# A change to a kernel

A Trainium2 kernel in raw Bass. Each change is traced through the code before it is run; then its result is given, and at the end why.

## The inputs

From the reference program:

~~~python
kernel_name = 'mk_vit_tower_d1_tok_img768_r4_0978e2'
~~~

The reference program's inputs, by name, type and shape:

~~~text
x: float32 [64, 3, 224, 224]
L0_tok_W: float32 [192, 768]
L0_tok_b: float32 [192]
L0_tok_class_token: float32 [1, 192]
L0_tok_pos_embed: float32 [197, 192]
L0_attn_w_qkv: float32 [192, 576]
L0_attn_w_proj: float32 [192, 192]
L0_attn_b_proj: float32 [192]
L0_ffn_router_w: float32 [8, 192]
L0_ffn_w1: float32 [8, 192, 768]
L0_ffn_b1: float32 [8, 768]
L0_ffn_w2: float32 [8, 768, 192]
L0_ffn_b2: float32 [8, 192]
~~~

## The kernel

This version passes the check below. Parts that the changes do not touch are left out, as marked.

~~~python
from contextlib import ExitStack
import numpy as np
import concourse.bass as bass
from concourse import mybir
F32 = mybir.dt.float32
F16 = mybir.dt.float16
BF16 = mybir.dt.bfloat16
U16 = mybir.dt.uint16
U32 = mybir.dt.uint32
I32 = mybir.dt.int32
ALU = mybir.AluOpType
ACT = mybir.ActivationFunctionType
AX = mybir.AxisListType
IMGS, CHANS, SIDE, NPATCH = 64, 3, 224, 14
PATCH = SIDE // NPATCH
SEQ = NPATCH * NPATCH + 1
D = 192
DIN = CHANS * PATCH * PATCH
KIN = DIN // 128
HEADS, DH = 12, 16
REACH = 6
WINDOWS, QUERIES, KEYS = 7, 30, 42
SLOTS = 8
TRIO, QUADS = 3, 4
VKEYS, VCOLS = TRIO * KEYS, HEADS * (DH + 1)
ROWS = 100
SPAN = 2 * ROWS
TILE_ROWS = (ROWS, SEQ - ROWS)
QUERY_WIDTH = QUERIES * (WINDOWS - 1) + 32
KEY_WIDTH = QUERIES * (WINDOWS - 1) + KEYS
assert WINDOWS * QUERIES >= SEQ and QUERIES + 2 * REACH <= KEYS and TRIO * QUADS == HEADS
EXPERTS, FF = 8, 768
MF = FF // 128
WS = 64.0
EPS = 1e-5
MASKED = -1e30
CHOSEN = 2
TOKENS = IMGS * SEQ
NUMBER_AT = 2 * D
WEIGHT_AT = NUMBER_AT + 2
PAYLOAD = WEIGHT_AT + 2 * EXPERTS
BATCH = 384
PARTS = BATCH // 128
REGION = TOKENS + BATCH
SPARE = EXPERTS * REGION
BATCHES = (CHOSEN * TOKENS + EXPERTS * (BATCH - 1)) // BATCH
HEAD = (BATCHES - 2) % 4
HEAD += 4 * (HEAD < 3)
THIRD_UP, THIRD_SHIFT = 171, 9
assert PARTS == 3 and all(n * THIRD_UP >> THIRD_SHIFT == n // 3 for n in range((TOKENS + BATCH) // 128 + 1))
STEPS, COUNTS_READ = 25, 13
PART_AT = (0, 5, 11, COUNTS_READ, STEPS)
STACK = [list(range(128)), list(range(128, 192)) + list(range(64)), list(range(64, 192))]
PRODUCTS = [(0, 0, 0), (1, 1, 0), (2, 2, 0), (0, 0, 1), (1, 1, 1)]
def need(eng, sem, value):
    if not isinstance(value, int) or value > 0:
        eng.wait_ge(sem, value)
def need_apart(eng, sem, value, met):
    eng.wait_ge(*met)
    eng.wait_ge(sem, value)
def pipeline(eng, body):
    for t in range(8):
        body(t, t % 4, t // 4)
    with eng.Fori(2, IMGS // 4) as p:
        for k in range(4):
            body(4 * p + k, k, p)
    for t in range(IMGS, IMGS + 8):
        body(t, t % 4, t // 4)
def runs(t, behind):
    return not isinstance(t, int) or behind <= t < IMGS + behind
def images(n):
    return min(n, IMGS) if isinstance(n, int) else n
def groups(t, k, p, behind):
    return 2 * p + (k - behind) // 2, (k - behind) % 2 == 0 and runs(t, behind)
EARLY = 7
def expert_loaded(t):
    if isinstance(t, int):
        if 1 <= t <= EARLY:
            return t - 1
        if IMGS <= t < IMGS + EXPERTS - EARLY:
            return t - IMGS + EARLY
    return None
def vit_tower(nc, xt, w_embed, bias_tab, pos, w_qk, w_v, w_p, b_p, router, w1, b1, w2, b2,
              ident, band, above, numbers, token_no, fill, region_at, out):
    sorted_dram = nc.dram_tensor("sorted_scratch", (SPARE + BATCH, PAYLOAD), U16).ap()
    with ExitStack() as ctx:
        def sb(name, shape, dt):
            return ctx.enter_context(nc.sbuf_tensor(name, shape, dt))
# ... lines 89 to 99 left out
def attention_part(nc, xt, w_embed, bias_tab, pos, w_qk, w_v, w_p, b_p, router, w1, w2, b1, ident, band,
                   above, token_no, region_at, numbers, fill, ident16, w1s, w2s, b1s, ones16,
                   batch_row, batch_expert, sorted_dram, out):
    v_handle = nc.dram_tensor("v_scratch", (4, KEY_WIDTH, VCOLS), F32)
    v_dram = v_handle.ap()
    with ExitStack() as ctx:
        def sb(name, shape, dt):
            return ctx.enter_context(nc.sbuf_tensor(name, shape, dt))
        def pb(name, shape, dt):
            return ctx.enter_context(nc.psum_tensor(name, shape, dt))
        def sem(name):
            return ctx.enter_context(nc.semaphore(name))
# ... lines 112 to 118 left out
        tab = sb("tab", [ROWS, 2, D], F32)
# ... lines 120 to 123 left out
        for name, cols in (("wqk", 2 * D), ("wv", D), ("wp", D), ("wr", EXPERTS)):
# ... lines 125 to 130 left out
        MAP = [1, BATCHES, EXPERTS]
        region_end = [sb(f"region_end{k}", [128, EXPERTS], F32) for k in range(2)]
        patches = [sb(f"patches{k}", [128, KIN, SPAN], F32) for k in range(2)]
        fill_rows = patches[0][:].rearrange("p a n -> p (a n)")[:, 0:PARTS * PAYLOAD // 2].bitcast(U16).rearrange("p (r c) -> p r c", r=PARTS)
        zero_rows = patches[1][:].rearrange("p a n -> p (a n)")[:, 0:PARTS * D]
        h1 = [sb(f"h1_{k}", [ROWS, 2, D], F32) for k in range(4)]
        st1 = sb("st1", [ROWS, 2, 6], F32)
        mv1 = sb("mv1", [ROWS, 2, 2], F32)
        rs1 = sb("rs1", [ROWS, 2], F32)
        xn1 = sb("xn1", [ROWS, 2, D], F32)
# ... lines 141 to 143 left out
        qk16 = [sb(f"qk16_{k}", [128, 2, 3, QUERY_WIDTH], F16) for k in range(2)]
        k_diag = sb("k_diag", [128, 2, HEADS, KEY_WIDTH], F16)
        v_rows = sb("v_rows", [ROWS, 2, HEADS, DH + 1], F32)
        v_diag = [sb(f"v_diag{k}", [VKEYS, WINDOWS, VCOLS], F32) for k in range(2)]
# ... lines 148 to 160 left out
        on = sb("on", [128, 2, D], F32)
# ... lines 162 to 166 left out
        rs2 = sb("rs2", [ROWS, 2], F32)
        xn2 = sb("xn2", [ROWS, 2, D], F32)
        xT2 = sb("xT2", [128, 2, 3, ROWS], F16)
        payload = sb("payload", [ROWS, 8, PAYLOAD], U16)
        T8 = [ROWS, 4, EXPERTS]
        logit = sb("logit", T8, F32)
        chosen = [sb(f"chosen{k}", T8, F32) for k in range(CHOSEN)]
        scaled = [sb(f"scaled{k}", T8, F32) for k in range(CHOSEN)]
        tmp = sb("tmp", T8, F32)
        marks = sb("marks", T8, F16)
        top, best, second, ratio = (sb(n, [ROWS, 4], F32) for n in ("top", "best", "second", "ratio"))
        place_f = sb("place_f", [ROWS, 4, CHOSEN], F32)
        place = [sb(f"place{k}", [ROWS, 4, CHOSEN], U32) for k in range(2)]
        near = pb("near", [128, 512], F32)
        token_bank = pb("token_bank", [128, 512], F32)
        far = pb("far", [128, 512], F32)
# ... lines 183 to 192 left out
        s = {n: sem(n) for n in names}
        s_patch = [sem(f"patches_in{k}") for k in range(2)]
        s_vin = [sem(f"v_in{k}") for k in range(2)]
        s_sent = [sem(f"sent{k}") for k in range(4)]
        SENT = 16 * 2 * CHOSEN
        KDMA, VDMA = 16 * HEADS, 16 * TRIO
        def slot(n, c):
            return 4 * n + c < WINDOWS
        block = ctx.enter_context(nc.Block())
        @block.sync
        def _(sp):
            for dst, src in ((we[:], w_embed), (tab[:], bias_tab), (post[:], pos)):
                sp.dma_start(dst, src).then_inc(s["first_in"], 16)
            sp.dma_start(patches[0][:], xt[0:1].rearrange("a p k n -> p (a k) n")).then_inc(s_patch[0], 16)
            for dst, src in ((identf[:], ident), (bandf, band),
                             (weights32["wqk"], w_qk), (weights32["wv"], w_v),
                             (weights32["wp"], w_p), (weights32["wr"], router), (above32, above), (tokens[:], token_no)):
                sp.dma_start(dst, src).then_inc(s["load_c"], 16)
            sp.dma_start(region_end[0][:], region_at).then_inc(s["load_c"], 16)
            sp.wait_ge(s["zero_mem"], 1)
# ... lines 213 to 215 left out
            after = REACH + SPAN
            sp.dma_start(v_dram[:, 0:REACH, :].rearrange("a r c -> r a c"), v_diag[0][0:REACH, 0:4, :]).then_inc(s["pad_set"], 16)
            sp.dma_start(v_dram[:, after:KEY_WIDTH, :].rearrange("a r c -> r a c"), v_diag[0][0:KEY_WIDTH - after, 0:4, :]).then_inc(s["pad_set"], 16)
            def body(t, k, p):
                g, a = t - 1, t - 2
                if runs(t, 0) and not (isinstance(t, int) and t == 0):
                    need(sp, s["embedded"], t - 1)
                    src = xt[t:t + 1] if isinstance(t, int) else xt[bass.ds(t, 1)]
                    sp.dma_start(patches[k % 2][:], src.rearrange("a p k n -> p (a k) n")).then_inc(s_patch[k % 2], 16)
                if runs(t, 2):
                    if runs(t, 3):
                        sp.wait_ge(s["max_set"], 2 * a)
                    else:
                        sp.wait_ge(s["qk_lo_set"], a + 1)
                    for h in range(HEADS):
                        chunk, at = (1, DH * h) if h < 8 else (2, 64 + DH * (h - 8))
                        to = DH * (h % 8)
                        sp.dma_start(k_diag[to:to + DH, :, h, REACH:REACH + SPAN],
                                     qk16[k % 2][at:at + DH, :, chunk, 0:SPAN]).then_inc(s["k_diag_set"], 16)
                    sp.wait_ge(s["v_out"], 16 * (a + 1))
                    if isinstance(t, int) and t == 2:
                        sp.wait_ge(s["pad_set"], 32)
                    for r in range(TRIO):
                        src = bass.AP(v_handle, ((k - 2) % 4 * KEY_WIDTH) * VCOLS + r * QUADS * (DH + 1),
                                      [[VCOLS, KEYS], [QUERIES * VCOLS, WINDOWS], [1, QUADS * (DH + 1)]])
                        cols = slice(r * QUADS * (DH + 1), (r + 1) * QUADS * (DH + 1))
                        sp.dma_start(v_diag[k % 2][r * KEYS:(r + 1) * KEYS, :, cols], src).then_inc(s_vin[k % 2], 16)
                if runs(t, 1):
                    sp.wait_ge(s["v_set"], g + 1)
                    sp.dma_start(v_dram[(k - 1) % 4, REACH:REACH + SPAN, :].rearrange("(n p) c -> p n c", n=2),
                                 v_rows[:].rearrange("p n h d -> p n (h d)")).then_inc(s["v_out"], 16)
                if isinstance(t, int) and t == EARLY - 1:
                    sp.dma_start(b1s[:], b1).then_inc(s["later_in"], 16)
                if isinstance(t, int) and t == IMGS + 2:
                    sp.wait_ge(s["embedded"], IMGS)
                    sp.dma_start(fill_rows, fill).then_inc(s["later_in"], 16)
                if isinstance(t, int) and t == IMGS + 3:
                    sp.wait_ge(s["split_lo"], EXPERTS)
                    sp.dma_start(number, numbers).then_inc(s["later_in"], 16)
                    sp.dma_start(base, region_at[0:1, :]).then_inc(s["later_in"], 16)
# ... lines 256 to 267 left out
        def _(pool):
            pool.memset(half_pow[:], -0.5)
            pool.memset(eps[:], EPS)
            pool.memset(bp32[:], 0.0)
            pool.memset(bp[:], 0.0).then_inc(s["zero_mem"], 1)
            pool.wait_ge(s["zero_mem"], 1)
            pool.memset(ones16[:], 1.0)
            pool.memset(carrier[:], 0.0).then_inc(s["carried"], 1)
            for e in range(EXPERTS):
                pool.memset(rank[:, e:e + 1], float(EXPERTS - e))
            for a in qk16:
                pool.memset(a[:], 0.0)
            for a in v_diag:
                pool.memset(a[:], 0.0)
            pool.memset(v_rows[:], WS)
            pool.memset(k_diag[:], 0.0).then_inc(s["zero_mem"], 1)
            def rsqrt(mv, rs, number, n_th):
                pool.wait_ge(s["aggr" + number], n_th)
                pool.tensor_tensor(mv[:, :, 1], mv[:, :, 1], eps[0:ROWS, :], ALU.add).then_inc(s["var" + number], 1)
                pool.wait_ge(s["var" + number], n_th)
                need(pool, s["normed" + number], n_th - 1)
                pool.tensor_tensor(rs[:], mv[:, :, 1], half_pow[0:ROWS, :], ALU.pow).then_inc(s["rstd" + number], 1)
            def body(t, k, p):
                f, c, d = t, t - 3, t - 4
                if runs(t, 4):
                    rsqrt(mv2, rs2, "2", d + 1)
                    pool.wait_ge(s["hi2"], d + 1)
                    dst = payload[:, 2 * k:2 * k + 2, :].bitcast(F16)
                    pool.tensor_tensor(dst[:, :, D:2 * D], xn2[:], dst[:, :, 0:D], ALU.subtract).then_inc(s["lo2"], 1)
                if isinstance(t, int) and t == IMGS + 2:
                    pool.wait_ge(s["embedded"], IMGS)
                    pool.memset(zero_rows, 0.0).then_inc(s["zero_mem"], 1)
                if runs(t, 0):
                    rsqrt(mv1, rs1, "1", f + 1)
                    pool.wait_ge(s["hi1"], f + 1)
                    need(pool, s["turned1"], f)
                    pool.tensor_tensor(xs1[:, :, D:], xn1[:], xs1[:, :, 0:D], ALU.subtract).then_inc(s["lo1"], 1)
                if runs(t, 3):
                    pool.wait_ge(s["o_hi_set"], c + 1)
                    need(pool, s["o_turned"], c)
                    pool.tensor_tensor(os_[:, :, D:], on[:], os_[:, :, 0:D], ALU.subtract).then_inc(s["o_lo_set"], 1)
                if runs(t, 7):
                    grp, gk = 2 * p + (k - 7) // 2, (k - 7) // 2 % 2
                    pool.wait_ge(s["step"], STEPS * (grp + 1))
                    pool.wait_ge(s["carried"], t - 6)
                    pool.tensor_tensor(carrier[:, 1:2], carrier[:, 0:1], carrier[:, 0:1], ALU.mult).then_inc(s["carried"], 1)
                    for n in range(2):
                        rows = TILE_ROWS[n]
                        for j in range(CHOSEN):
                            at = place[gk][0:rows, 2 * ((k - 7) % 2) + n, j:j + 1]
                            pool.indirect_dma_start(out=sorted_dram, out_offset=bass.IndirectOffsetOnAxis(ap=at, axis=0),
                                                    in_=payload[0:rows, 2 * ((k + 1) % 4) + n, :], in_offset=None).then_inc(s_sent[(k + 1) % 4], 16)
            pipeline(pool, body)
            for k in range(4):
                pool.wait_ge(s_sent[k], SENT * IMGS // 4)
        @block.scalar
        def _(act):
            act.wait_ge(s["load_c"], 16 * 9)
            act.copy(ident16[:], identf[:])
            act.copy(identb[:], identf[:])
            act.copy(above16[:], above32)
            act.copy(bandb[:], bandf).then_inc(s["setup2"], 1)
            for name, w in weights32.items():
                act.mul(weights16[name][0][:], w, WS).then_inc(s["weights"], 1)
# ... lines 332 to 334 left out
            def pieces(bank):
                return bank[:].bitcast(F16)[:, 0:6 * ROWS].rearrange("p (n c r) -> p n c r", n=2, c=3)
            def body(t, k, p):
# ... lines 338 to 368 left out
                if runs(t, 1):
# ... lines 370 to 374 left out
                    if isinstance(t, int) and t == 1:
                        act.wait_ge(s["zero_mem"], 2)
                    act.copy(v_rows[:, :, :, 0:DH], token_bank[0:ROWS, 0:2 * D].rearrange("p (n x e) -> p n x e", n=2, e=DH)).then_inc(s["v_set"], 1)
                if runs(t, 3):
                    need(act, s["pv_done"], c)
                    for n in range(2):
                        act.wait_ge(s["prob_turned"], 2 * c + n + 1)
                        act.copy(pT[:, n].rearrange("p m q -> p (m q)"), scores[0:VKEYS, n, :]).then_inc(s["p_set"], 1)
                if runs(t, 4):
                    act.wait_ge(s["h2_set"], d + 1)
                    for n in range(2):
                        at, rows = d * SEQ + ROWS * n, TILE_ROWS[n]
                        to = out[at:at + rows, :] if isinstance(at, int) else out[bass.ds(at, rows), :]
                        act.dma_start(to, h2[0:rows, n, :]).then_inc(s["h2_out"], 16)
                    act.wait_ge(s["normed2"], d + 1)
                    need(act, s_sent[k], SENT * (p - 1))
                    act.copy(payload[:, 2 * k:2 * k + 2, 0:D].bitcast(F16), xn2[:]).then_inc(s["hi2"], 1)
                if e is not None:
                    act.wait_ge(s["staged"], 32 * (e + 1))
                    act.mul(w1s[0][:, e], stage1[:], WS)
                    act.mul(w2s[0][:, e], stage2[:], WS).then_inc(s["split_hi"], 1)
                if runs(t, 0):
                    act.wait_ge(s["normed1"], f + 1)
                    need(act, s["turned1"], f)
                    act.copy(xs1[:, :, 0:D], xn1[:]).then_inc(s["hi1"], 1)
                grp, due = groups(t, k, p, 6)
                if due:
                    act.wait_ge(s["step"], STEPS * grp + PART_AT[1] + 2)
                    act.activation(ratio[:], second[:], ACT.Exp).then_inc(s["weighed"], 1)
                if runs(t, 3):
                    act.wait_ge(s["norm_done"], c + 1)
                    need(act, s["o_turned"], c)
                    act.copy(os_[:, :, 0:D], on[:]).then_inc(s["o_hi_set"], 1)
            pipeline(act, body)
            act.wait_ge(s["h2_out"], 32 * IMGS)
        @block.vector
        def _(dve):
# ... lines 412 to 414 left out
            def statistics(h, st, mv, number, n_th):
                need(dve, s["rstd" + number], n_th - 1)
                for n in range(2):
                    ins = dve.bn_stats(st[:, n, :], h[:, n, :])
                ins.then_inc(s["stats" + number], 1)
                need_apart(dve, s["stats" + number], n_th, (s["first_in"], 48))
                for n in range(2):
                    ins = dve.bn_aggr(mv[:, n, :], st[:, n, :])
                ins.then_inc(s["aggr" + number], 1)
            def normalise(h, mv, rs, xn, number, n_th):
                dve.wait_ge(s["rstd" + number], n_th)
                need(dve, s["lo" + number], n_th - 1)
                for n in range(2):
                    ins = dve.tensor_scalar(xn[:, n, :], h[:, n, :], mv[:, n, 0:1], rs[:, n:n + 1], ALU.subtract, ALU.mult)
                ins.then_inc(s["normed" + number], 1)
            def over_experts(x):
                return x[:].unsqueeze(2).to_broadcast(T8)
            def route_steps(grp, gk, part):
                count = [PART_AT[part]]
                def then(ins):
                    count[0] += 1
                    ins.then_inc(s["step"], 1)
                    dve.wait_ge(s["step"], STEPS * grp + count[0])
                def choose(j):
                    then(dve.tensor_reduce(best[:], tmp[:], AX.X, ALU.max))
                    then(dve.tensor_tensor(chosen[j][:], tmp[:], over_experts(best), ALU.is_equal))
                ranks = rank[:].unsqueeze(1).to_broadcast(T8)
                if part == 0:
                    dve.wait_ge(s["logit_set"], 2 * grp + 2)
                    then(dve.tensor_reduce(top[:], logit[:], AX.X, ALU.max))
                    then(dve.tensor_tensor(logit[:], logit[:], over_experts(top), ALU.subtract))
                    then(dve.scalar_tensor_tensor(out=tmp[:], in0=logit[:], scalar=0.0, in1=ranks, op0=ALU.is_ge, op1=ALU.mult))
                    choose(0)
                if part == 1:
                    then(dve.scalar_tensor_tensor(out=logit[:], in0=chosen[0][:], scalar=MASKED, in1=logit[:], op0=ALU.mult, op1=ALU.add))
                    then(dve.tensor_reduce(second[:], logit[:], AX.X, ALU.max))
                    then(dve.tensor_tensor(tmp[:], logit[:], over_experts(second), ALU.is_ge))
                    then(dve.tensor_tensor(tmp[:], tmp[:], ranks, ALU.mult))
                    choose(1)
                    dve.tensor_tensor(marks[:], chosen[0][:], chosen[1][:], ALU.add).then_inc(s["marks_set"], 1)
                if part == 2:
                    dve.wait_ge(s["counted"], grp + 1)
                    old, new = region_end[gk], region_end[1 - gk]
                    then(dve.tensor_tensor(tmp[:], counts[:, 0:4, :], old[0:ROWS, :].unsqueeze(1).to_broadcast(T8), ALU.add))
                    then(dve.tensor_tensor(new[0:ROWS, :], counts[:, 4, :], old[0:ROWS, :], ALU.add))
                if part == 3:
                    for j in range(CHOSEN):
                        then(dve.tensor_tensor(scaled[j][:], chosen[j][:], tmp[:], ALU.mult))
                        then(dve.tensor_reduce(place_f[:, :, j], scaled[j][:], AX.X, ALU.add))
                    then(dve.tensor_scalar(place[gk][:], place_f[:], 0.0, None, ALU.add))
                    dve.wait_ge(s["weighed"], grp + 1)
                    then(dve.tensor_scalar(best[:], ratio[:], 1.0, None, ALU.add))
                    then(dve.reciprocal(best[:], best[:]))
                    then(dve.tensor_tensor(ratio[:], ratio[:], best[:], ALU.mult))
                    for j, share in enumerate((best, ratio)):
                        then(dve.scalar_tensor_tensor(out=scaled[j][:], in0=chosen[j][:], scalar=1.0 / WS, in1=over_experts(share),
                                                      op0=ALU.mult, op1=ALU.mult))
                    mine = payload[:, 4 * gk:4 * gk + 4, :]
                    then(dve.tensor_tensor(mine[:, :, WEIGHT_AT:PAYLOAD].bitcast(F32), scaled[0][:], scaled[1][:], ALU.add))
                    img = tokens[:, 2 * grp:2 * grp + 2, :] if isinstance(grp, int) else tokens[:, bass.ds(2 * grp, 2), :]
                    then(dve.tensor_scalar(mine[:, :, NUMBER_AT:WEIGHT_AT].bitcast(U32).rearrange("p (i n) c -> p i (n c)", i=2),
                                           img, 0.0, None, ALU.add))
                assert count[0] == PART_AT[part + 1], count[0]
            def body(t, k, p):
                f, g, a, c, d, b = (t - n for n in range(6))
                grp, due = groups(t, k, p, 7)
                if due:
                    route_steps(grp, (k - 7) // 2 % 2, 2)
                    route_steps(grp, (k - 7) // 2 % 2, 3)
                if runs(t, 1):
                    dve.wait_ge(s["qk_hi_set"], g + 1)
                    dve.tensor_tensor(qk16[(k - 1) % 2][:, 1, :, 0:SPAN], qk[:, 0:3, 0:SPAN], qk16[(k - 1) % 2][:, 0, :, 0:SPAN],
                                      ALU.subtract).then_inc(s["qk_lo_set"], 1)
                if runs(t, 4):
                    dve.wait_ge(s["proj_done"], d + 1)
                    need(dve, s["h2_out"], 32 * d)
                    dve.scalar_tensor_tensor(out=h2[:].rearrange("p n c -> p (n c)"), in0=far[0:ROWS, 0:2 * D], scalar=1.0 / WS,
                                             in1=h1[k][:].rearrange("p n c -> p (n c)"), op0=ALU.mult, op1=ALU.add).then_inc(s["h2_set"], 1)
                    dve.wait_ge(s["h2_set"], d + 1)
                    statistics(h2, st2, mv2, "2", d + 1)
                grp, due = groups(t, k, p, 6)
                if due:
                    route_steps(grp, (k - 6) // 2 % 2, 0)
                if runs(t, 4):
                    normalise(h2, mv2, rs2, xn2, "2", d + 1)
                if runs(t, 0):
                    dve.wait_ge(s["embedded"], f + 1)
                    dve.tensor_tensor(h1[k][:], near[0:ROWS, 0:2 * D].rearrange("p (n c) -> p n c", n=2), tab[:],
                                      ALU.add).then_inc(s["h1_set"], 1)
                    dve.wait_ge(s["h1_set"], f + 1)
                    statistics(h1[k], st1, mv1, "1", f + 1)
                grp, due = groups(t, k, p, 6)
                if due:
                    route_steps(grp, (k - 6) // 2 % 2, 1)
                if runs(t, 0):
                    normalise(h1[k], mv1, rs1, xn1, "1", f + 1)
                if isinstance(t, int) and t == 0:
                    for n, name in enumerate(weights32):
                        dve.wait_ge(s["weights"], n + 1)
# ... lines 514 to 517 left out
                    dve.scalar_tensor_tensor(out=bp[32:33, :], in0=bp32[32:33, :], scalar=WS, in1=bp[32:33, :],
                                             op0=ALU.mult, op1=ALU.subtract).then_inc(s["setup2"], 1)
                if runs(t, 3):
                    dve.wait_ge(s["pv_done"], c + 1)
                    o = mixed[:, 0:2 * VCOLS].rearrange("p (n h e) -> p n h e", n=2, h=HEADS)
                    dve.reciprocal(rden[:], o[:, :, :, DH]).then_inc(s["den_set"], 1)
                    dve.wait_ge(s["den_set"], c + 1)
                    need(dve, s["o_lo_set"], c)
# ... lines 526 to 549 left out
            def then(ins):
                steps[0] += 1
                ins.then_inc(s["table_step"], 1)
                dve.wait_ge(s["table_step"], steps[0])
# ... lines 554 to 577 left out
        def _(pe):
            def turn(src, dst, place):
                rows = src.shape[0]
                for n in range(2):
                    for c in range(3):
                        at = place(n, c)
                        ins = pe.transpose(dst[:, at:at + rows], src[:, n, 128 * c:128 * c + 128], ident16[0:rows, 0:rows])
                return ins
            def body(t, k, p):
# ... lines 587 to 594 left out
                def embed(n, part):
                    for x in part:
                        ins = pe.matmul(near[0:ROWS, n * D:n * D + D], patches[k % 2][:, x, n * ROWS:n * ROWS + ROWS],
                                        we[:, x, :], start=(x == 0), stop=(x == KIN - 1))
                    return ins
# ... lines 600 to 613 left out
                if runs(t, 1):
                    pe.wait_ge(s["lo1"], g + 1)
                    need(pe, s["v_set"], g)
                    turn(xs1, token_bank[:].bitcast(F16), lambda n, c: (3 * n + c) * ROWS).then_inc(s["turned1"], 1)
                if runs(t, 4):
                    pe.wait_ge(s["o_lo_set"], d + 1)
                    need(pe, s["h2_set"], d)
                    turn(os_, far[:].bitcast(F16), lambda n, c: (2 * c + n) * 128).then_inc(s["o_turned"], 1)
                if runs(t, 0):
                    embed(0, range(4, KIN))
                if runs(t, 5):
# ... lines 625 to 627 left out
                    else:
                        pe.wait_ge(s["v_set"], IMGS)
                        pe.wait_ge(s["xT2_set"], b)
                    slot_of = 2 * ((k - 5) % 4)
                    turn(payload[:, slot_of:slot_of + 2, :].bitcast(F16), token_bank[:].bitcast(F16), lambda n, c: (3 * n + c) * ROWS)\
                        .then_inc(s["turned2"], 1)
                if runs(t, 1):
# ... lines 635 to 641 left out
                if runs(t, 5):
# ... lines 643 to 645 left out
                    else:
                        pe.wait_ge(s["h2_set"], IMGS)
                    for n in range(2):
                        for j, (x, w, half) in enumerate(PRODUCTS):
# ... lines 650 to 675 left out
                if runs(t, 0):
                    embed(1, range(KIN)).then_inc(s["embedded"], 1)
                if runs(t, 3):
                    pe.wait_ge(s["p_set"], 2 * (c + 1))
                    pe.wait_ge(s_vin[(k - 3) % 2], VDMA * ((k - 3) // 2 + 1 + 2 * p))
                    need(pe, s["norm_done"], c)
                    if counted:
                        pe.wait_ge(s["step"], STEPS * grp + COUNTS_READ)
                    for n in range(2):
                        for m in range(QUADS):
# ... lines 686 to 692 left out
                if runs(t, 2):
                    pe.wait_ge(s["k_diag_set"], KDMA * (a + 1))
                    for n in range(2):
                        pe.matmul(scores[:, n, 0:HEADS * KEYS].rearrange("p (h c) -> p h c", c=KEYS), identb[:],
# ... lines 697 to 709 left out
def batch_pipeline(eng, body):
    for u in range(HEAD):
        body(u, u % 4, u // 4)
    with eng.Fori(0, (BATCHES - 2 - HEAD) // 4) as p:
        for k in range(HEAD, HEAD + 4):
            body(4 * p + k, k % 4, p + k // 4)
    for u in range(BATCHES - 2, BATCHES):
        body(u, u % 4, u // 4)
def experts_part(nc, sorted_dram, batch_row, batch_expert, ident16, w1s, w2s, b1s, b2, out):
    with ExitStack() as ctx:
        def sb(name, shape, dt):
            return ctx.enter_context(nc.sbuf_tensor(name, shape, dt))
        def pb(name, shape, dt):
            return ctx.enter_context(nc.psum_tensor(name, shape, dt))
        def sem(name):
            return ctx.enter_context(nc.semaphore(name))
        rows = [sb(f"rows{k}", [128, PARTS, PAYLOAD], U16) for k in range(4)]
# ... lines 727 to 742 left out
        s_sent = [sem(f"e_sent{k}") for k in range(2)]
        SENT = 16 * PARTS
        block = ctx.enter_context(nc.Block())
        def last(u, back=0):
            return isinstance(u, int) and u >= BATCHES - 1 - back
        def rows_in(eng, k, p):
            eng.wait_ge(s_rows[k], 16 * (p + 1))
        def expert_of(eng, u):
            at = batch_expert[0:1, u:u + 1] if isinstance(u, int) else batch_expert[0:1, bass.ds(u, 1)]
            return eng.value_load(at, min_val=0, max_val=EXPERTS - 1)
        @block.sync
        def _(sp):
            def load(u, k):
                at = batch_row[0:1, u:u + 1] if isinstance(u, int) else batch_row[0:1, bass.ds(u, 1)]
                row = sp.value_load(at, min_val=0, max_val=SPARE)
                sp.dma_start(rows[k][:], sorted_dram[bass.ds(row, BATCH), :].rearrange("(p r) c -> p r c", r=PARTS))\
                  .then_inc(s_rows[k], 16)
            load(0, 0)
            load(1, 1)
            sp.dma_start(b2s[:], b2.to_broadcast([128, EXPERTS, D])).then_inc(s["b2_in"], 16)
            def body(u, k, p):
                if not last(u, 1):
                    need(sp, s["turned"], u - 1)
                    need(sp, s["meta_set"], u - 1)
                    load(u + 2, (k + 2) % 4)
            batch_pipeline(sp, body)
        @block.gpsimd
        def _(pool):
            pool.memset(carrier[:], 0.0).then_inc(s["memory"], 1)
            pool.wait_ge(s["memory"], 1)
            def body(u, k, p):
                pool.wait_ge(s["y_set"], u + 1)
                need(pool, s_sent[1 - k % 2], SENT * (2 * p + (k + 1) // 2))
                need(pool, s["carried"], u)
                pool.tensor_tensor(carrier[:, 1:2], carrier[:, 0:1], carrier[:, 0:1], ALU.mult).then_inc(s["carried"], 1)
                for n in range(PARTS):
                    pool.indirect_dma_start(out=out, out_offset=bass.IndirectOffsetOnAxis(ap=token[k][:, n:n + 1], axis=0),
                                            in_=y[k % 2][:, n, :], in_offset=None, compute_op=ALU.add).then_inc(s_sent[k % 2], 16)
            batch_pipeline(pool, body)
            for k in range(2):
                pool.wait_ge(s_sent[k], SENT * ((BATCHES + 1 - k) // 2))
        @block.scalar
        def _(act):
            def take(u, k):
                act.wait_ge(s["turned"], u + 1)
                need(act, s["up_done"], MF * (u - 1))
                act.copy(xT[k % 2][:].rearrange("p n c r -> p (n c r)"), turned[:].rearrange("p b n -> p (b n)").bitcast(F16)[:, 0:3 * BATCH])\
                   .then_inc(s["xT_set"], 1)
            def gelu(u, k):
                act.wait_ge(s["meta_set"], u + 1)
                for m in range(MF):
                    act.wait_ge(s["up_done"], MF * u + m + 1)
                    need(act, s["lo_done"], MF // 2 * (u - 1) + m // 2 + 1)
                    act.activation(act_out[:, m, :], up[m % 3][:], ACT.Gelu, bias=bias[k % 2][:, m:m + 1], scale=1.0 / WS)\
                       .then_inc(s["gelu_done"], 1)
            take(0, 0)
            take(1, 1)
            gelu(0, 0)
            def body(u, k, p):
                if not last(u, 1):
                    take(u + 2, k + 2)
                if not last(u):
                    gelu(u + 1, k + 1)
            batch_pipeline(act, body)
        @block.vector
        def _(dve):
            def meta(u, k, p):
                e = expert_of(dve, u)
                rows_in(dve, k, p)
                need(dve, s["gelu_done"], MF * (u - 1))
                dve.tensor_scalar(bias[k % 2][:], b1s[:, bass.ds(e, 1), :].rearrange("p a m -> p (a m)"), 0.0, None, ALU.add)
                dve.tensor_scalar(bias2[k][:], b2s[:, bass.ds(e, 1), :].rearrange("p a d -> p (a d)"), WS, None, ALU.mult)
                dve.tensor_scalar(weight[k][:], rows[k][:, :, WEIGHT_AT:PAYLOAD].bitcast(F32)[:, :, bass.ds(e, 1)].rearrange("p n a -> p (n a)"),
                                  0.0, None, ALU.add)
                dve.tensor_copy(token[k][:], rows[k][:, :, NUMBER_AT:WEIGHT_AT].bitcast(U32).rearrange("p n a -> p (n a)"))\
                   .then_inc(s["meta_set"], 1)
            def split(u, k):
                for j in range(MF // 2):
                    m = slice(2 * j, 2 * j + 2)
                    dve.wait_ge(s["gelu_done"], MF * u + 2 * j + 2)
                    need(dve, s["down_done"], u - 1)
                    dve.tensor_copy(g_hi[k % 2][:, m, :], act_out[:, m, :]).then_inc(s["hi_done"], 1)
                    dve.wait_ge(s["hi_done"], MF // 2 * u + j + 1)
                    dve.tensor_tensor(g_lo[k % 2][:, m, :], act_out[:, m, :], g_hi[k % 2][:, m, :], ALU.subtract).then_inc(s["lo_done"], 1)
            dve.wait_ge(s["b2_in"], 16)
            meta(0, 0, 0)
            meta(1, 1, 0)
            split(0, 0)
            def body(u, k, p):
                if not last(u):
                    split(u + 1, k + 1)
                need(dve, s_sent[k % 2], SENT * (2 * p + k // 2))
                if not last(u, 1):
                    meta(u + 2, (k + 2) % 4, p + (k + 2) // 4)
                dve.wait_ge(s["down_done"], u + 1)
                wide = [128, PARTS, D]
                dst = y[k % 2][:]
                dve.tensor_tensor(dst, down[:, :, 0:D], bias2[k][:].unsqueeze(1).to_broadcast(wide), ALU.add).then_inc(s["biased"], 1)
                dve.wait_ge(s["biased"], u + 1)
                dve.tensor_tensor(dst, dst, weight[k][:].unsqueeze(2).to_broadcast(wide), ALU.mult).then_inc(s["y_set"], 1)
            batch_pipeline(dve, body)
        @block.tensor
        def _(pe):
            def turn(u, k, p):
                rows_in(pe, k, p)
                need(pe, s["xT_set"], u)
                for n in range(PARTS):
                    for c in range(3):
                        bank, at = (3 * n + c) // 8, (3 * n + c) % 8 * 128
                        ins = pe.transpose(turned[:, bank, :].bitcast(F16)[:, at:at + 128], rows[k][:, n, 128 * c:128 * c + 128].bitcast(F16), ident16[:])
                ins.then_inc(s["turned"], 1)
            def up_product(u, k, e):
                pe.wait_ge(s["xT_set"], u + 1)
                for m in range(MF):
                    need(pe, s["gelu_done"], MF * u + m - 2)
                    for j, (c, w, h) in enumerate(PRODUCTS):
                        ins = pe.matmul(up[m % 3][:], w1s[h][:, bass.ds(e, 1), w, 128 * m:128 * m + 128].rearrange("p a c -> p (a c)"),
                                        xT[k % 2][:, :, c, :], start=(j == 0), stop=(j == len(PRODUCTS) - 1))
                    ins.then_inc(s["up_done"], 1)
            def down_product(u, k, e):
                pe.wait_ge(s["lo_done"], MF // 2 * (u + 1))
                need(pe, s["biased"], u)
                for n in range(PARTS):
                    dst = down[:, n, 0:D]
                    cols = slice(128 * n, 128 * n + 128)
                    for m in range(MF):
                        high, low = (w2s[h][:, bass.ds(e, 1), m, :] for h in range(2))
                        pe.matmul(dst, g_hi[k % 2][:, m, cols], high, start=(m == 0), stop=False)
                        pe.matmul(dst, g_hi[k % 2][:, m, cols], low, start=False, stop=False)
                        ins = pe.matmul(dst, g_lo[k % 2][:, m, cols], high, start=False, stop=(m == MF - 1))
                ins.then_inc(s["down_done"], 1)
            turn(0, 0, 0)
            turn(1, 1, 0)
            up_product(0, 0, expert_of(pe, 0))
            def body(u, k, p):
                if not last(u, 1):
                    turn(u + 2, (k + 2) % 4, p + (k + 2) // 4)
                if not last(u):
                    up_product(u + 1, k + 1, expert_of(pe, u + 1))
                down_product(u, k, expert_of(pe, u))
            batch_pipeline(pe, body)
# ... lines 884 to 886 left out
    patches = np.asarray(x).reshape(IMGS, CHANS, NPATCH, PATCH, NPATCH, PATCH).transpose(0, 1, 3, 5, 2, 4)
    patches = patches.reshape(IMGS, KIN, 128, SEQ - 1).transpose(0, 2, 1, 3)
    xt = np.zeros((IMGS, 128, KIN, SPAN), f)
    xt[..., 1:SEQ] = patches
    def two_tiles(a):
        a = np.concatenate([a, np.zeros((SPAN - SEQ, D), f)])
        return np.ascontiguousarray(a.reshape(2, ROWS, D).transpose(1, 0, 2))
    def stacked(w):
        return np.ascontiguousarray(np.asarray(w)[np.array(STACK)].transpose(1, 0, 2))
# ... lines 896 to 931 left out
def kernel(**inputs):
# ... lines 933 to 936 left out
    for name, a in lay_out(**inputs).items():
        a = np.ascontiguousarray(a)
        arrays[f"in_{name}"] = a
        args[name] = nc.dram_tensor(f"in_{name}", a.shape, mybir.dt.from_np(a.dtype), kind="ExternalInput").ap()
    args["out"] = nc.dram_tensor("out_0", (TOKENS + BATCH, D), F32, kind="ExternalOutput").ap()
# ... lines 942 to 945 left out
~~~

## The check

Each version is built for the chip and then run in the instruction-level simulator with its race detector on. The run must end, and the outputs must be finite and agree with the reference within bounds. A version can fail by a data race, a semaphore race, a deadlock, NaN or inf, wrong values, a read of memory that it has not written, or a refusal by the build. The simulator fills memory that was never written with NaN and refuses most reads of bytes that still belong to an earlier tile.

## Change 1, to the kernel above

~~~diff
--- before.py
+++ after.py
@@ -19,6 +19,7 @@
 KIN = DIN // 128
 HEADS, DH = 12, 16
 REACH = 6
+RING = 8
 WINDOWS, QUERIES, KEYS = 7, 30, 42
 SLOTS = 8
 TRIO, QUADS = 3, 4
@@ -59,19 +60,19 @@
     eng.wait_ge(*met)
     eng.wait_ge(sem, value)
 def pipeline(eng, body):
-    for t in range(8):
-        body(t, t % 4, t // 4)
-    with eng.Fori(2, IMGS // 4) as p:
-        for k in range(4):
-            body(4 * p + k, k, p)
-    for t in range(IMGS, IMGS + 8):
-        body(t, t % 4, t // 4)
+    for t in range(2 * RING):
+        body(t, t % RING, t // RING)
+    with eng.Fori(2, IMGS // RING) as p:
+        for k in range(RING):
+            body(RING * p + k, k, p)
+    for t in range(IMGS, IMGS + RING):
+        body(t, t % RING, t // RING)
 def runs(t, behind):
     return not isinstance(t, int) or behind <= t < IMGS + behind
 def images(n):
     return min(n, IMGS) if isinstance(n, int) else n
 def groups(t, k, p, behind):
-    return 2 * p + (k - behind) // 2, (k - behind) % 2 == 0 and runs(t, behind)
+    return RING // 2 * p + (k - behind) // 2, (k - behind) % 2 == 0 and runs(t, behind)
 EARLY = 7
 def expert_loaded(t):
     if isinstance(t, int):
@@ -167,7 +168,7 @@
         rs2 = sb("rs2", [ROWS, 2], F32)
         xn2 = sb("xn2", [ROWS, 2, D], F32)
         xT2 = sb("xT2", [128, 2, 3, ROWS], F16)
-        payload = sb("payload", [ROWS, 8, PAYLOAD], U16)
+        payload = sb("payload", [ROWS, 2 * RING, PAYLOAD], U16)
         T8 = [ROWS, 4, EXPERTS]
         logit = sb("logit", T8, F32)
         chosen = [sb(f"chosen{k}", T8, F32) for k in range(CHOSEN)]
@@ -193,7 +194,7 @@
         s = {n: sem(n) for n in names}
         s_patch = [sem(f"patches_in{k}") for k in range(2)]
         s_vin = [sem(f"v_in{k}") for k in range(2)]
-        s_sent = [sem(f"sent{k}") for k in range(4)]
+        s_sent = [sem(f"sent{k}") for k in range(RING)]
         SENT = 16 * 2 * CHOSEN
         KDMA, VDMA = 16 * HEADS, 16 * TRIO
         def slot(n, c):
@@ -217,13 +218,9 @@
             sp.dma_start(v_dram[:, 0:REACH, :].rearrange("a r c -> r a c"), v_diag[0][0:REACH, 0:4, :]).then_inc(s["pad_set"], 16)
             sp.dma_start(v_dram[:, after:KEY_WIDTH, :].rearrange("a r c -> r a c"), v_diag[0][0:KEY_WIDTH - after, 0:4, :]).then_inc(s["pad_set"], 16)
             def body(t, k, p):
-                g, a = t - 1, t - 2
-                if runs(t, 0) and not (isinstance(t, int) and t == 0):
-                    need(sp, s["embedded"], t - 1)
-                    src = xt[t:t + 1] if isinstance(t, int) else xt[bass.ds(t, 1)]
-                    sp.dma_start(patches[k % 2][:], src.rearrange("a p k n -> p (a k) n")).then_inc(s_patch[k % 2], 16)
-                if runs(t, 2):
-                    if runs(t, 3):
+                g, a = t - 2, t - 3
+                if runs(t, 3):
+                    if runs(t, 4):
                         sp.wait_ge(s["max_set"], 2 * a)
                     else:
                         sp.wait_ge(s["qk_lo_set"], a + 1)
@@ -231,18 +228,22 @@
                         chunk, at = (1, DH * h) if h < 8 else (2, 64 + DH * (h - 8))
                         to = DH * (h % 8)
                         sp.dma_start(k_diag[to:to + DH, :, h, REACH:REACH + SPAN],
-                                     qk16[k % 2][at:at + DH, :, chunk, 0:SPAN]).then_inc(s["k_diag_set"], 16)
+                                     qk16[(k - 3) % 2][at:at + DH, :, chunk, 0:SPAN]).then_inc(s["k_diag_set"], 16)
                     sp.wait_ge(s["v_out"], 16 * (a + 1))
-                    if isinstance(t, int) and t == 2:
+                    if isinstance(t, int) and t == 3:
                         sp.wait_ge(s["pad_set"], 32)
                     for r in range(TRIO):
-                        src = bass.AP(v_handle, ((k - 2) % 4 * KEY_WIDTH) * VCOLS + r * QUADS * (DH + 1),
+                        src = bass.AP(v_handle, ((k - 3) % 4 * KEY_WIDTH) * VCOLS + r * QUADS * (DH + 1),
                                       [[VCOLS, KEYS], [QUERIES * VCOLS, WINDOWS], [1, QUADS * (DH + 1)]])
                         cols = slice(r * QUADS * (DH + 1), (r + 1) * QUADS * (DH + 1))
-                        sp.dma_start(v_diag[k % 2][r * KEYS:(r + 1) * KEYS, :, cols], src).then_inc(s_vin[k % 2], 16)
-                if runs(t, 1):
+                        sp.dma_start(v_diag[(k - 3) % 2][r * KEYS:(r + 1) * KEYS, :, cols], src).then_inc(s_vin[(k - 3) % 2], 16)
+                if runs(t, 0) and not (isinstance(t, int) and t == 0):
+                    need(sp, s["embedded"], t - 1)
+                    src = xt[t:t + 1] if isinstance(t, int) else xt[bass.ds(t, 1)]
+                    sp.dma_start(patches[k % 2][:], src.rearrange("a p k n -> p (a k) n")).then_inc(s_patch[k % 2], 16)
+                if runs(t, 2):
                     sp.wait_ge(s["v_set"], g + 1)
-                    sp.dma_start(v_dram[(k - 1) % 4, REACH:REACH + SPAN, :].rearrange("(n p) c -> p n c", n=2),
+                    sp.dma_start(v_dram[(k - 2) % 4, REACH:REACH + SPAN, :].rearrange("(n p) c -> p n c", n=2),
                                  v_rows[:].rearrange("p n h d -> p n (h d)")).then_inc(s["v_out"], 16)
                 if isinstance(t, int) and t == EARLY - 1:
                     sp.dma_start(b1s[:], b1).then_inc(s["later_in"], 16)
@@ -291,14 +292,17 @@
                 f, c, d = t, t - 3, t - 4
                 if runs(t, 4):
                     rsqrt(mv2, rs2, "2", d + 1)
+                if runs(t, 0):
+                    rsqrt(mv1, rs1, "1", f + 1)
+                if runs(t, 4):
                     pool.wait_ge(s["hi2"], d + 1)
-                    dst = payload[:, 2 * k:2 * k + 2, :].bitcast(F16)
+                    at = 2 * ((k - 4) % RING)
+                    dst = payload[:, at:at + 2, :].bitcast(F16)
                     pool.tensor_tensor(dst[:, :, D:2 * D], xn2[:], dst[:, :, 0:D], ALU.subtract).then_inc(s["lo2"], 1)
                 if isinstance(t, int) and t == IMGS + 2:
                     pool.wait_ge(s["embedded"], IMGS)
                     pool.memset(zero_rows, 0.0).then_inc(s["zero_mem"], 1)
                 if runs(t, 0):
-                    rsqrt(mv1, rs1, "1", f + 1)
                     pool.wait_ge(s["hi1"], f + 1)
                     need(pool, s["turned1"], f)
                     pool.tensor_tensor(xs1[:, :, D:], xn1[:], xs1[:, :, 0:D], ALU.subtract).then_inc(s["lo1"], 1)
@@ -307,7 +311,7 @@
                     need(pool, s["o_turned"], c)
                     pool.tensor_tensor(os_[:, :, D:], on[:], os_[:, :, 0:D], ALU.subtract).then_inc(s["o_lo_set"], 1)
                 if runs(t, 7):
-                    grp, gk = 2 * p + (k - 7) // 2, (k - 7) // 2 % 2
+                    grp, gk = 4 * p + (k - 7) // 2, (k - 7) // 2 % 2
                     pool.wait_ge(s["step"], STEPS * (grp + 1))
                     pool.wait_ge(s["carried"], t - 6)
                     pool.tensor_tensor(carrier[:, 1:2], carrier[:, 0:1], carrier[:, 0:1], ALU.mult).then_inc(s["carried"], 1)
@@ -316,10 +320,10 @@
                         for j in range(CHOSEN):
                             at = place[gk][0:rows, 2 * ((k - 7) % 2) + n, j:j + 1]
                             pool.indirect_dma_start(out=sorted_dram, out_offset=bass.IndirectOffsetOnAxis(ap=at, axis=0),
-                                                    in_=payload[0:rows, 2 * ((k + 1) % 4) + n, :], in_offset=None).then_inc(s_sent[(k + 1) % 4], 16)
+                                                    in_=payload[0:rows, 2 * ((k - 7) % RING) + n, :], in_offset=None).then_inc(s_sent[(k - 7) % RING], 16)
             pipeline(pool, body)
-            for k in range(4):
-                pool.wait_ge(s_sent[k], SENT * IMGS // 4)
+            for k in range(RING):
+                pool.wait_ge(s_sent[k], SENT * IMGS // RING)
         @block.scalar
         def _(act):
             act.wait_ge(s["load_c"], 16 * 9)
@@ -387,8 +391,9 @@
                         to = out[at:at + rows, :] if isinstance(at, int) else out[bass.ds(at, rows), :]
                         act.dma_start(to, h2[0:rows, n, :]).then_inc(s["h2_out"], 16)
                     act.wait_ge(s["normed2"], d + 1)
-                    need(act, s_sent[k], SENT * (p - 1))
-                    act.copy(payload[:, 2 * k:2 * k + 2, 0:D].bitcast(F16), xn2[:]).then_inc(s["hi2"], 1)
+                    need(act, s_sent[(k - 4) % RING], SENT * (p + (k - 4) // RING))
+                    at = 2 * ((k - 4) % RING)
+                    act.copy(payload[:, at:at + 2, 0:D].bitcast(F16), xn2[:]).then_inc(s["hi2"], 1)
                 if e is not None:
                     act.wait_ge(s["staged"], 32 * (e + 1))
                     act.mul(w1s[0][:, e], stage1[:], WS)
@@ -429,7 +434,8 @@
                 ins.then_inc(s["normed" + number], 1)
             def over_experts(x):
                 return x[:].unsqueeze(2).to_broadcast(T8)
-            def route_steps(grp, gk, part):
+            def route_steps(grp, pair, part):
+                gk, ring = pair % 2, pair % (RING // 2)
                 count = [PART_AT[part]]
                 def then(ins):
                     count[0] += 1
@@ -469,7 +475,7 @@
                     for j, share in enumerate((best, ratio)):
                         then(dve.scalar_tensor_tensor(out=scaled[j][:], in0=chosen[j][:], scalar=1.0 / WS, in1=over_experts(share),
                                                       op0=ALU.mult, op1=ALU.mult))
-                    mine = payload[:, 4 * gk:4 * gk + 4, :]
+                    mine = payload[:, 4 * ring:4 * ring + 4, :]
                     then(dve.tensor_tensor(mine[:, :, WEIGHT_AT:PAYLOAD].bitcast(F32), scaled[0][:], scaled[1][:], ALU.add))
                     img = tokens[:, 2 * grp:2 * grp + 2, :] if isinstance(grp, int) else tokens[:, bass.ds(2 * grp, 2), :]
                     then(dve.tensor_scalar(mine[:, :, NUMBER_AT:WEIGHT_AT].bitcast(U32).rearrange("p (i n) c -> p i (n c)", i=2),
@@ -479,8 +485,8 @@
                 f, g, a, c, d, b = (t - n for n in range(6))
                 grp, due = groups(t, k, p, 7)
                 if due:
-                    route_steps(grp, (k - 7) // 2 % 2, 2)
-                    route_steps(grp, (k - 7) // 2 % 2, 3)
+                    route_steps(grp, (k - 7) // 2, 2)
+                    route_steps(grp, (k - 7) // 2, 3)
                 if runs(t, 1):
                     dve.wait_ge(s["qk_hi_set"], g + 1)
                     dve.tensor_tensor(qk16[(k - 1) % 2][:, 1, :, 0:SPAN], qk[:, 0:3, 0:SPAN], qk16[(k - 1) % 2][:, 0, :, 0:SPAN],
@@ -489,25 +495,25 @@
                     dve.wait_ge(s["proj_done"], d + 1)
                     need(dve, s["h2_out"], 32 * d)
                     dve.scalar_tensor_tensor(out=h2[:].rearrange("p n c -> p (n c)"), in0=far[0:ROWS, 0:2 * D], scalar=1.0 / WS,
-                                             in1=h1[k][:].rearrange("p n c -> p (n c)"), op0=ALU.mult, op1=ALU.add).then_inc(s["h2_set"], 1)
+                                             in1=h1[k % 4][:].rearrange("p n c -> p (n c)"), op0=ALU.mult, op1=ALU.add).then_inc(s["h2_set"], 1)
                     dve.wait_ge(s["h2_set"], d + 1)
                     statistics(h2, st2, mv2, "2", d + 1)
                 grp, due = groups(t, k, p, 6)
                 if due:
-                    route_steps(grp, (k - 6) // 2 % 2, 0)
+                    route_steps(grp, (k - 6) // 2, 0)
+                if runs(t, 0):
+                    dve.wait_ge(s["embedded"], f + 1)
+                    dve.tensor_tensor(h1[k % 4][:], near[0:ROWS, 0:2 * D].rearrange("p (n c) -> p n c", n=2), tab[:],
+                                      ALU.add).then_inc(s["h1_set"], 1)
+                    dve.wait_ge(s["h1_set"], f + 1)
+                    statistics(h1[k % 4], st1, mv1, "1", f + 1)
                 if runs(t, 4):
                     normalise(h2, mv2, rs2, xn2, "2", d + 1)
-                if runs(t, 0):
-                    dve.wait_ge(s["embedded"], f + 1)
-                    dve.tensor_tensor(h1[k][:], near[0:ROWS, 0:2 * D].rearrange("p (n c) -> p n c", n=2), tab[:],
-                                      ALU.add).then_inc(s["h1_set"], 1)
-                    dve.wait_ge(s["h1_set"], f + 1)
-                    statistics(h1[k], st1, mv1, "1", f + 1)
                 grp, due = groups(t, k, p, 6)
                 if due:
-                    route_steps(grp, (k - 6) // 2 % 2, 1)
+                    route_steps(grp, (k - 6) // 2, 1)
                 if runs(t, 0):
-                    normalise(h1[k], mv1, rs1, xn1, "1", f + 1)
+                    normalise(h1[k % 4], mv1, rs1, xn1, "1", f + 1)
                 if isinstance(t, int) and t == 0:
                     for n, name in enumerate(weights32):
                         dve.wait_ge(s["weights"], n + 1)
@@ -628,7 +634,7 @@
                     else:
                         pe.wait_ge(s["v_set"], IMGS)
                         pe.wait_ge(s["xT2_set"], b)
-                    slot_of = 2 * ((k - 5) % 4)
+                    slot_of = 2 * ((k - 5) % RING)
                     turn(payload[:, slot_of:slot_of + 2, :].bitcast(F16), token_bank[:].bitcast(F16), lambda n, c: (3 * n + c) * ROWS)\
                         .then_inc(s["turned2"], 1)
                 if runs(t, 1):
@@ -677,7 +683,7 @@
                     embed(1, range(KIN)).then_inc(s["embedded"], 1)
                 if runs(t, 3):
                     pe.wait_ge(s["p_set"], 2 * (c + 1))
-                    pe.wait_ge(s_vin[(k - 3) % 2], VDMA * ((k - 3) // 2 + 1 + 2 * p))
+                    pe.wait_ge(s_vin[(k - 3) % 2], VDMA * ((k - 3) // 2 + 1 + RING // 2 * p))
                     need(pe, s["norm_done"], c)
                     if counted:
                         pe.wait_ge(s["step"], STEPS * grp + COUNTS_READ)
~~~

### Trace

1. The hunks in order.
 - `RING = 8`; `pipeline` unrolls 16 trips, then `Fori(2, IMGS // RING)` with 8 bodies, then 8 more; `groups` scales by `RING // 2`.
 - `payload` goes from 8 to 16 row slots; `s_sent` goes from 4 to 8 semaphores.
 - SP: `k_diag`/`v_diag` loads move to lag 3, the patch load follows them, and the `v_dram` store moves to lag 2.
 - Pool: `rsqrt` "1" moves ahead of the `hi2` wait; payload slot `(k - 4) % RING`; scatter slot and semaphore `(k - 7) % RING`; final waits.
 - ACT: the `s_sent` wait and the payload slot.
 - DVE: `route_steps` takes `pair`, giving `gk` and `ring`; `h1[k % 4]`; `normalise` "2" moves behind the h1 block.
 - PE: `slot_of`, and the `s_vin` count.

2. Trip counts. Prologue t = 0..15, loop p = 2..7 gives t = 16..63, epilogue t = 64..71. The old code also ended at 71. `groups`: t = 8p + k, so (t − behind)//2 = 4p + (k − behind)//2. At t = 23 (p = 2, k = 7) with behind 7, grp = 8 = (23 − 7)/2. Correct.

3. SP order. Call the patch load P, the diagonal load K and the v store V. Old issue order: P(t), K(t−2), V(t−1), P(t+1), K(t−1). New: K(t−2), P(t+1), V(t−1), K(t−1). Only P(t+1) and V(t−1) swap. Can V starve behind P? P(t+1) waits `embedded` ≥ t, met by image t−1, which PE finishes in body t−1. PE makes the v product of t−1 in body t, so P's wait never depends on V(t−1). K(a) needs `v_out` 16(a+1), and V(a) is issued just before it. No cycle appears here.

4. SP indices. `qk16[(k - 3) % 2]`, `v_diag[(k - 3) % 2]` and `s_vin[(k - 3) % 2]` follow the parity of a = t − 3. The `v_dram` slot is a % 4 on the load, and g % 4 with g = t − 2 on the store. For a = 0 (t = 3), `runs(t, 4)` is false, so `qk_lo_set` ≥ 1 is used, and `pad_set` is awaited there. For a = 1, `max_set` ≥ 2. These match the old cases one trip later. PE's `s_vin` count at t = 19 (p = 2, k = 3) is VDMA·(0 + 1 + 8) = 9 loads of even parity, and c = 16 is the ninth even image. Correct.

5. DVE order. `normalise` "2" for d now stands behind `embedded` f + 1. Does PE need it before `embed(1, ...)`? PE turns the payload of b = t − 5, whose `lo2` comes from the previous Pool body. It also needs `o_lo_set` d + 1 and `h2_set` d, both earlier. Pool runs `rsqrt` "2", then `rsqrt` "1", each before any `hi2` wait. DVE issues `aggr2` and `aggr1` before waiting on `rstd2`, so both are met. ACT blocks on `normed2` only after its own lag-1 and lag-3 copies. The printed lines close this with no cycle; parts of the PE and ACT bodies are left out.

6. `h1[k % 4]`. h2 of d = t − 4 reads the slot that image t later overwrites. The read precedes the `h2_set` d + 1 wait, and the h1 write follows that wait in the same DVE body. Ordered.

7. Payload slots. ACT writes slot d % 8 after `s_sent[d % 8]` ≥ SENT·(p + (k − 4)//8) = SENT·(d // 8). For d = 8 (p = 1, k = 4) that is 64, i.e. image 0's four scatters of 16. Pool `lo2`, PE `slot_of` and the scatter `(k - 7) % RING` use the same map. DVE's `ring` = grp % 4 gives rows 4·ring..4·ring + 3, images 2grp and 2grp + 1. Final waits: 64·64/8 = 512 per semaphore, eight images each. All agree.

8. What else did the old `s_sent` wait protect? `place = [sb(f"place{k}", [ROWS, 4, CHOSEN], U32) for k in range(2)]` is unchanged: two buffers, selected by `gk = pair % 2`. DVE writes `place[gk]` in part 3 of group grp. Scatters of images 2grp and 2grp + 1 read it as `IndirectOffsetOnAxis(ap=at, axis=0)`. Group grp + 2 overwrites it.
 Before the change, hi2 of image d waited for all scatters of image d − 4. Group 2 (images 4 and 5) therefore could not be normalised into the payload until images 0 and 1 had been sent. DVE part 0 of group 2 waited on `logit_set`, downstream of that copy, so `place[0]` was free before part 3 wrote it.

9. After the change, group 2 by hand. Images 4 and 5 use slots 4 and 5; ACT's wait value is SENT·0, so `need` skips it. DVE writes `place[0]` for group 2 at t = 11 with `then(dve.tensor_scalar(place[gk][:], place_f[:], ...))`. Group 0's scatters were issued by Pool at t = 7 and 8. Middle trip: group 8 writes `place[0]` at t = 23. The newest `s_sent` wait that DVE can have learned of, through the lo2 chain of image 18, concerns image 10. Group 6 owns images 12 and 13, so their completion is not covered.

10. Does another chain cover it? DVE at t = 11 has seen `lo1` from Pool body 9, later in Pool's stream than the scatters of body 8. That shows those DMAs were issued, not that they ended. `step`, `carried`, `counted` and `weighed` carry no DMA completion. The Trainium skill (DMA page) makes the completion semaphore the ordering a kernel author has for a DMA. It also says GpSimd's Q7 cores generate the descriptors, so the offsets might already be consumed by then; it does not say when an indirect DMA finishes reading its offset operand. In the experts part, `need(dve, s_sent[k % 2], ...)` stands before `meta`, which rewrites `token` slot u − 2, the offsets of exactly the scatter awaited. That guard treats offsets as held until completion. So `place` has lost its guard if the offset read counts as part of the DMA.

11. Remaining places. `payload` grows by 8·402·2 = 6432 bytes per partition; the full total cannot be formed because allocations are left out. PE's wait on `s_patch` is left out, so its count under the new p cannot be checked. New operands keep their old types and memories.

12. Weighing. The ring, group and semaphore arithmetic holds, and no deadlock shows in the printed lines. The one fault found is the write of `place[gk]` two groups later, formerly ordered by the four-image ring and now reached by no `s_sent` wait. The values would probably still be right, since the scatters are about three trips old, so the likely failure is a reported data race between DVE's write and the scatter's offset read. The doubt is whether that read is charged to the DMA or to Pool's issue.

Verdict before the run: it fails with a data race (chance of passing: 36 in 100).

### Result

The version failed with a data race.

~~~text
RaceCondition: Single-core race (core 0)
WRITE(place0) without proper synchronization with prior op READ(place0) that updates sent0 to 16, but this WRITE only waited on sent0 >= 0.
Prior Instruction I-921 :  PL DMACopy out=[dt.uint16@sorted_scratch_set:[[402, 104320], [1, 402]]] in=[dt.uint16@payload_set:[[6432, 100], [1, 402]], dt.uint32@place0_set:[[8, 100], [1, 1]], R[Pool_last_index_919]] queue=qPoolDynamic mode=Copy oob_is_err=True cce_op=AluOpType.bypass single_packet=False ant_dge_precooked=False  update:S[sent0]+=16
Current Instruction I-3417 : DVE TensorScalarPtr wait:S[step]>=67 out=[dt.uint32@place0_set:[[8, 100], [1, 8]]] in=[dt.float32@place_f_set:[[8, 100], [1, 8]], 0] op0=AluOpType.add reverse0=False op1=AluOpType.bypass reverse1=False apply_transpose=False is_tensor_scalar_addr=False is_scalar_tensor_tensor=False is_tensor_tensor_scan=False negate_second_output=False  update:S[step]++1
~~~

## Trying a fix

Steps 8 to 10 found it: `I-921` is an image-0 scatter reading `place0`, and `I-3417` is group 2's write, its `step` 67 being 2·25 + 17. `sent0 >= 0` shows no completion awaited. `place` must lengthen with the payload ring, four groups, on both engines.

~~~diff
--- before.py
+++ after.py
@@ -178,5 +178,5 @@
         top, best, second, ratio = (sb(n, [ROWS, 4], F32) for n in ("top", "best", "second", "ratio"))
         place_f = sb("place_f", [ROWS, 4, CHOSEN], F32)
-        place = [sb(f"place{k}", [ROWS, 4, CHOSEN], U32) for k in range(2)]
+        place = [sb(f"place{k}", [ROWS, 4, CHOSEN], U32) for k in range(RING // 2)]
         near = pb("near", [128, 512], F32)
         token_bank = pb("token_bank", [128, 512], F32)
@@ -312,5 +312,5 @@
                     pool.tensor_tensor(os_[:, :, D:], on[:], os_[:, :, 0:D], ALU.subtract).then_inc(s["o_lo_set"], 1)
                 if runs(t, 7):
-                    grp, gk = 4 * p + (k - 7) // 2, (k - 7) // 2 % 2
+                    grp, gk = 4 * p + (k - 7) // 2, (k - 7) // 2 % (RING // 2)
                     pool.wait_ge(s["step"], STEPS * (grp + 1))
                     pool.wait_ge(s["carried"], t - 6)
@@ -468,5 +468,5 @@
                         then(dve.tensor_tensor(scaled[j][:], chosen[j][:], tmp[:], ALU.mult))
                         then(dve.tensor_reduce(place_f[:, :, j], scaled[j][:], AX.X, ALU.add))
-                    then(dve.tensor_scalar(place[gk][:], place_f[:], 0.0, None, ALU.add))
+                    then(dve.tensor_scalar(place[ring][:], place_f[:], 0.0, None, ALU.add))
                     dve.wait_ge(s["weighed"], grp + 1)
                     then(dve.tensor_scalar(best[:], ratio[:], 1.0, None, ALU.add))
~~~

Group 4 is now the first to rewrite `place0`. Its images 8 and 9 pass ACT only after `sent0` and `sent1` reach 64, and `logit_set` likely carries that order to DVE. Both engines select grp % 4. The cost is 64 bytes per partition and no new wait, so no new cycle. The remaining risk is a later fault in trips not yet reached or in left-out lines. Chance of passing: 83 in 100.

The patched version passed the check.

The run confirms that four `place` buffers, selected alike in DVE and Pool, satisfy the check; the patched version was not run on a chip. The patch cures the fault and costs 64 bytes per partition, with no wait added. "`place` must lengthen" is too strong: a DVE wait on `s_sent` before the write would order it too. The forecast's `logit_set` link was a guess at left-out lines, marked "likely". The printed lines give the order without it: group 4 writes `place0` at t = 15, and at t = 14 `normalise` waits for `lo2` ≥ 10, which follows ACT's waits on `sent0` and `sent1` for images 8 and 9. The printed lines show no further place to mend.

## Why change 1 failed

The rule comes from the message: a scatter holds its offset operand until its semaphore update. Before the change, the four-image wait in ACT, `need(act, s_sent[k], SENT * (p - 1))`, ordered each rewrite of a two-deep `place` after the scatters that read it.

The effect on a chip is unclear. The Trainium skill's DMA page has GpSimd's Q7 cores generate descriptors and makes the completion semaphore the ordering to rely on.

The trace in hindsight. The verdict and both forecasts, a data race and then a pass, were right. Step 8 decided it, with step 9 fixing the pair of groups. The first result settles the doubt of steps 10 and 12: the checker charges the offset read to the DMA.

Step 5 is false in "only after its own lag-1 and lag-3 copies": the lag-3 `act.copy(os_[:, :, 0:D], on[:])` stands after the `normed2` wait. The patched version keeps that order and passes.

The printed lines bear out step 9's "lo2 chain of image 18" only as far as image 17: at t = 22 `normalise` needs `lo2` ≥ 18, which is met by image 17, whose `s_sent` wait concerns image 9. Image 18 could count only through `counted`, whose PE lines are left out. The conclusion holds either way.

Step 10's "carry no DMA completion" is true for group 2 but too wide as a rule: from t = 12 ACT's `weighed` increment follows its nonzero `s_sent` wait in the same body, though for an image too old to cover `place`.

Other counts hold when recomputed: 64 per image, 512 at the end, 6432 bytes, nine even loads. Step 5's absence of a cycle and step 8's `logit_set` link rest partly on left-out lines.

To carry over. When a ring is deepened, list every smaller buffer that relied on the old ring's completion wait, indirect-DMA offset tables included, and check that some remaining wait on the DMA's semaphore still precedes each reuse.
